# A change to a kernel

A Trainium2 kernel in Tile. Each change is traced through the code before it is run; then its result is given, and at the end why.

## The inputs

The reference program's inputs, by name, type and shape:

~~~text
x: float32 [16, 192, 32, 32]
L0_conv_ln_w: float32 [192]
L0_conv_ln_b: float32 [192]
L0_conv_w_up: float32 [192, 768]
L0_conv_b_up: float32 [768]
L0_conv_conv_k: float32 [384, 4]
L0_conv_conv_b: float32 [384]
L0_conv_w_q: float32 [384, 384]
L0_conv_w_k: float32 [384, 384]
L0_conv_w_i: float32 [1152, 12]
L0_conv_b_i: float32 [12]
L0_conv_w_f: float32 [1152, 12]
L0_conv_b_f: float32 [12]
L0_conv_skip: float32 [384]
L0_conv_mh_w: float32 [384]
L0_conv_mh_b: float32 [384]
L0_conv_w_down: float32 [384, 192]
L0_conv_b_down: float32 [192]
L0_conv_w_lin: float32 [192, 192]
L0_conv_b_lin: float32 [192]
L0_conv_conv2_w: float32 [192, 192, 3, 3]
L0_conv_conv2_b: float32 [192]
L0_conv_bn_g: float32 [192]
L0_conv_bn_b: float32 [192]
L1_conv_norm_w: float32 [192]
L1_conv_norm_b: float32 [192]
L1_conv_skip_scale: float32 [1]
L1_conv_in_proj_w: float32 [768, 192]
L1_conv_conv_w: float32 [384, 4]
L1_conv_conv_b: float32 [384]
L1_conv_x_proj_w: float32 [44, 384]
L1_conv_dt_proj_w: float32 [384, 12]
L1_conv_dt_proj_b: float32 [384]
L1_conv_A_log: float32 [384, 16]
L1_conv_D: float32 [384]
L1_conv_out_proj_w: float32 [192, 384]
L1_conv_proj_w: float32 [192, 192]
L1_conv_proj_b: float32 [192]
L2_conv_w: float32 [192, 1, 3, 3]
L2_conv_b: float32 [192]
L2_conv_gamma: float32 [192]
L2_conv_beta: float32 [192]
L3_conv_W_in: float32 [192, 768]
L3_conv_b_in: float32 [768]
L3_conv_conv_w: float32 [384, 1, 4, 4]
L3_conv_conv_b: float32 [384]
L3_conv_x_proj_w: float32 [4, 44, 384]
L3_conv_dt_proj_w: float32 [4, 384, 12]
L3_conv_dt_proj_b: float32 [4, 384]
L3_conv_A_log: float32 [4, 384, 16]
L3_conv_Ds: float32 [4, 384]
L3_conv_ln_g: float32 [384]
L3_conv_ln_b: float32 [384]
L3_conv_W_out: float32 [384, 192]
L3_conv_b_out: float32 [192]
L3_conv_dw_w: float32 [192, 1, 3, 3]
L3_conv_dw_b: float32 [192]
L3_conv_bn_g: float32 [192]
L3_conv_bn_b: float32 [192]
L3_conv_bn_mean: float32 [192]
L3_conv_bn_var: float32 [192]
L3_conv_pw_w: float32 [192, 192]
L3_conv_pw_b: float32 [192]
L3_conv_r_w: float32 [2, 192]
L3_conv_r_b: float32 [2]
~~~

## The kernel

This version passes the check below. Parts that the changes do not touch are left out, as marked.

~~~python
import math
import numpy as np
import concourse.bacc as bacc
import concourse.bass as bass
import concourse.tile as tile
from concourse import mybir
from concourse.bass_utils import run_bass_kernel_spmd
F32 = mybir.dt.float32
AF = mybir.ActivationFunctionType
ALU = mybir.AluOpType
AX = mybir.AxisListType
PSUM = bass.MemoryType.PSUM
DRAM = bass.MemoryType.DRAM
ADD, SUB, MUL, MAX, MIN, POW = ALU.add, ALU.subtract, ALU.mult, ALU.max, ALU.min, ALU.pow
C = 192
HP = 96
DI = 384
S = 1024
W = 32
NH, DH = 12, 32
NS, RK = 16, 12
XD = RK + 2 * NS
U = 512
# ... lines 24 to 26 left out
class Pack:
    def __init__(self, parts):
        self.parts, self.cols, self.at = parts, [], {}
    def add(self, name, a):
        a = np.asarray(a, np.float32)
        self.at[name] = (sum(c.shape[1] for c in self.cols), a.shape[1])
        self.cols.append(a)
# ... lines 34 to 75 left out
def lay_out(a):
# ... lines 77 to 147 left out
    arrays = {k: np.ascontiguousarray(v) for k, v in arrays.items()}
    return arrays, p96.at, p128.at, const.at, const0.at
# ... lines 150 to 176 stand in the diff
class Chunk:
    def __init__(self, unit, c, g):
        self.unit, self.c, self.g = unit, c, g
        self.tok = slice(c * 128, c * 128 + 128)
class Unit:
    def __init__(self, b, half, colmajor, rev, carry_in, carry_out):
        self.b, self.half, self.colmajor, self.rev = b, half, colmajor, rev
        self.carry_in, self.carry_out = carry_in, carry_out
        self.c, self.diag, self.ready = {}, {}, False
class Program:
    def __init__(self, tc, ins, out, at):
        self.tc, self.nc, self.ins, self.out = tc, tc.nc, ins, out
        self.at96, self.at128, self.atc, self.atc0 = at
        self.nb = ins["x"].shape[0]
# ... lines 191 to 193 left out
    def v128(self, name, i=0, n=1):
        o = self.at128[name][0]
        return self.p128[:, o + i : o + i + n]
    def k(self, name, parts=128):
        o, n = self.atc[name]
        return self.const[:parts, o : o + n]
# ... lines 200 to 212 left out
    def run(self):
        tc, nc = self.tc, self.nc
        with tc.tile_pool(name="const", bufs=1) as cp, tc.tile_pool(name="scratch", bufs=1, space=DRAM) as dp:
# ... lines 216 to 220 left out
            self.y2 = dp.tile([self.nb, HP, 2, S], F32, name="y2")
# ... lines 222 to 224 left out
            self.sz3 = dp.tile([2, 2, 128, 3, 512], F32, name="sz3")
            self.bn0 = cp.tile([HP, 2, 2], F32, name="bn0")
            self.bn2 = cp.tile([HP, 2, 2], F32, name="bn2")
# ... lines 228 to 242 left out
    def group_norm(self, pool, psum, x):
        nc = self.nc
        st = pool.tile([HP, 2, 2, 6], F32, name="gnst")
        mv = pool.tile([HP, 2, 2], F32, name="gnmv")
        for m in range(2):
# ... lines 248 to 253 stand in the diff
        nc.vector.tensor_copy(mean, ps[:HP, :2])
        d = pool.tile([HP, 2], F32, name="gnd")
        nc.vector.tensor_tensor(d, mv[:, :, 0], mean, SUB)
# ... lines 257 to 267 stand in the diff
        mean = psum.tile([128, 512], F32, name="mm")
        for i, x in enumerate(xs):
# ... lines 270 to 275 stand in the diff
            nc.scalar.activation(sq[:p, :n], o, AF.Square)
            nc.tensor.matmul(var[:p, :n], ones, sq[:p, :n], start=i == 0, stop=i == len(xs) - 1)
        nc.scalar.activation(var[:p, :n], var[:p, :n], AF.Ln, bias=self.k("eps", p))
# ... lines 279 to 284 stand in the diff
            tc.tile_pool(name="w0", bufs=1) as wp,
            tc.tile_pool(name="s0", bufs=2) as sp,
            tc.tile_pool(name="b0", bufs=2) as bp,
            tc.tile_pool(name="d0", bufs=3, space=DRAM) as dp,
            tc.tile_pool(name="ps0", bufs=2, space=PSUM) as psum,
        ):
            self.layer0_weights(wp, bp, psum)
            self.stats = wp.tile([HP, 2, 2 * self.nb, 6], F32, name="stats")
            self.unit, self.image = {}, {}
            n = self.nb * S // 128
            side = Side()
            for i in range(1, self.nb * S // U):
                side.add("front", self.layer0_front(i, sp, bp, dp, psum), NCH * i - 3.9, NCH * i - 1.2)
            for b in range(self.nb - 1):
                for j in range(4):
                    at = 8 * b + 9.2 + 1.9 * j
                    side.add("conv", self.layer0_conv2(b, j, bp, psum), at, at + 1.9)
            finish(self.layer0_front(0, sp, bp, dp, psum))
# ... lines 303 to 305 left out
            finish(self.layer0_scores(chunks[0], bp, psum))
# ... lines 307 to 324 left out
        ps = psum.tile([128, 512], F32, name="mm")
# ... lines 326 to 340 left out
            ps = psum.tile([128, 512], F32, name="mm")
# ... lines 342 to 356 left out
    def layer0_conv2(self, b, part, bp, psum):
# ... lines 358 to 360 left out
        ps = psum.tile([128, 512], F32, name="conv", bufs=1)
        for t in range(9):
            for k in range(2):
                r0 = 16 * i + t // 3
                nc.tensor.matmul(
                    ps[:HP], self.w_c2[:, k, t, m * HP : (m + 1) * HP],
                    yp[:, k, r0 : r0 + 16, t % 3 : t % 3 + W],
# ... lines 368 to 371 left out
        nc.scalar.activation(y, ps[:HP], AF.Identity, bias=self.v96("0conv2_b", m))
        nc.vector.bn_stats(self.stats[:, m, 2 * b + i], y)
        nc.sync.dma_start(self.y0[b, :, m, i * 512 : (i + 1) * 512], y)
    def layer0_front(self, i, sp, bp, dp, psum):
# ... lines 376 to 378 left out
        carry = None if first else self.unit[i - 1]
        if first:
# ... lines 381 to 397 stand in the diff
            nc.gpsimd.memset(xin[:, :, 0:3], 0.0)
        else:
            nc.gpsimd.tensor_copy(xin[:, :, 0:3], carry["xin"][:, :, U : U + 3])
        xact = bp.tile([128, 3, U], F32, name="xact")
        sz = bp.tile([128, 3, U], F32, name="sz")
        for t in range(6):
            ps = psum.tile([128, 512], F32, name="mm")
            for m in range(2):
                nc.tensor.matmul(ps, self.w_up[:, m, t * 128 : (t + 1) * 128], xn[:, m], start=m == 0, stop=m == 1)
            if t < 3:
                nc.scalar.activation(xin[:, t, 3:], ps, AF.Identity, bias=self.b_up[:, t : t + 1])
            else:
                nc.scalar.activation(sz[:, t - 3], ps, AF.Identity, bias=self.b_up[:, t : t + 1])
            yield
            if t < 3:
                cv = xact[:, t]
                nc.vector.tensor_scalar(
                    cv, xin[:, t, 0:U], self.v128("0conv_k", 4 * t), self.v128("0conv_b", t), MUL, ADD
                )
                for j in range(1, 4):
                    nc.vector.scalar_tensor_tensor(
                        cv, xin[:, t, j : j + U], self.v128("0conv_k", 4 * t + j), cv, MUL, ADD
# ... lines 420 to 422 left out
            ps = psum.tile([128, 512], F32, name="mm")
# ... lines 424 to 436 left out
        for w, name, scale in ((self.w_q, "q", 1.0), (self.w_k, "k", DH**-0.5)):
            o = unit[name] = bp.tile([128, 3, U], F32, name=name)
            for t in range(3):
                ps = psum.tile([128, 512], F32, name="mm")
# ... lines 441 to 463 left out
        ps = psum.tile([128, 512], F32, name="mm")
# ... lines 465 to 475 left out
        nc.scalar.activation(a, f, AF.Abs, bias=bf)
        nc.scalar.activation(a, a, AF.Exp, scale=-1.0)
        nc.scalar.activation(a, a, AF.Ln, bias=self.k("one", NH))
# ... lines 479 to 507 left out
        ps = psum.tile([128, 512], F32, name="mm")
# ... lines 509 to 540 left out
        ps = psum.tile([128, 512], F32, name="mm")
# ... lines 542 to 545 left out
        ps = psum.tile([128, 512], F32, name="mm")
# ... lines 547 to 552 left out
    def layer0_step(self, g, n, chunks, sp, bp, psum):
        nc = self.nc
        k, new = chunks.get(g), None
# ... lines 556 to 559 left out
        if k:
            ev = k.e.rearrange("p (i j) t -> p j i t", j=4)
            p = []
            for j in range(4):
                p.append(bp.tile([128, 3, 128], F32, name="p", bufs=3))
# ... lines 565 to 567 left out
            if g + 1 < n:
                i, c = divmod(g + 1, NCH)
                new = chunks[g + 1] = Chunk(self.unit[i], c, g + 1)
# ... lines 571 to 576 left out
                it = psum.tile([128, 512], F32, name="mm")
# ... lines 578 to 607 left out
    def layer0_state(self, k, vr, last, bp, psum):
        nc = self.nc
        ps = psum.tile([128, 512], F32, name="mm")
# ... lines 611 to 615 left out
        new = k.state = bp.tile([128, 3, 132], F32, name="state")
# ... lines 617 to 625 left out
    def layer0_norm(self, k, h, sp, bp):
        nc = self.nc
        x = h[:, :, :DH]
        mean = sp.tile([128, NH], F32, name="mhm")
# ... lines 630 to 642 left out
        nc.scalar.activation(var, var, AF.Exp, scale=-0.5)
# ... lines 644 to 649 left out
        ps = psum.tile([128, 512], F32, name="mm")
# ... lines 651 to 657 left out
        nc.gpsimd.tensor_tensor(ht, ht, k.unit["xs"][:, :, k.tok], ADD)
    def layer0_down(self, unit, psum):
# ... lines 660 to 662 left out
        rows = U // W
        for m in range(2):
            ps = psum.tile([128, 512], F32, name="mm")
# ... lines 666 to 669 left out
            nc.vector.scalar_tensor_tensor(
                yp[:, m, 1 + rows * u : 1 + rows * (u + 1), 1 : 1 + W],
                ps[:HP].rearrange("p (a b) -> p a b", b=W), self.v96("0b_down", m),
                unit["xl"][:, m].rearrange("p (a b) -> p a b", b=W), ADD, ADD,
            )
    def scan_rows(self, seen, w_x, n, bp, dp, psum):
# ... lines 676 to 678 left out
        ps = psum.tile([128, 512], F32, name="mm")
        for t in range(3):
            nc.tensor.matmul(ps[:m], w_x[t], seen[:, t], start=t == 0, stop=t == 2)
        dbl = bp.tile([m, 512], F32, name="dbl", bufs=n)
        nc.scalar.activation(dbl, ps[:m], AF.Identity, bias=self.k("ones_row", m))
# ... lines 684 to 690 stand in the diff
        bt = bp.tile([128, 4, n, NS], F32, name="bt", bufs=4)
# ... lines 692 to 698 stand in the diff
        ident = self.k("ident")
        dbl, row, bt = rows
# ... lines 701 to 703 left out
        for t in range(3):
            ps = psum.tile([128, 512], F32, name="mm")
            nc.tensor.matmul(ps, w_dt[:, t * 128 : (t + 1) * 128], dbl, start=True, stop=True)
            e = bp.tile([128, 512], F32, name="lnsq", bufs=1)
# ... lines 708 to 714 stand in the diff
            o = slice(j * 512, (j + 1) * 512)
            if new:
                rows = xc[:, :, 512 * u.half : 512 * u.half + 512]
                ps = psum.tile([128, 512], F32, name="mm")
# ... lines 719 to 722 left out
            ps = psum.tile([128, 512], F32, name="mm")
            for i in range(4):
# ... lines 725 to 731 stand in the diff
        ident = self.k("ident")
        steps = [(u, n) for u in units for n in range(NS)]
        xbt, xb, da, h = {}, {}, {}, {}
        last = []
        def in_order(ins):
            if last:
                self.tc.add_manual_dep(
                    ins.ins, last.pop(), mybir.DependencyInfo(mybir.DependencyClass.NoSync, mybir.DependencyReason.DATA)
                )
            last.append(ins.ins.name)
        def times_b(i):
            if i >= len(steps):
                return
            u, n = steps[i]
            assert u.ready
            t = xbt[i] = bp.tile([128, 3, DI], F32, name="xbt")
            for c in range(3):
                nc.scalar.activation(t[:, c], u.ut[:, c], AF.Copy, scale=u.bt[:, c, n : n + 1])
            c_n = u.c[n] = bp.tile([128, 512], F32, name="cb", bufs=4)
            nc.sync.dma_start(c_n, u.row[n : n + 1, :].partition_broadcast(128))
        def diagonals(i):
            if i >= len(steps):
# ... lines 754 to 788 left out
        def times_c(i):
            u, n = steps[i]
            if u.carry_out is not None:
                end = 0 if u.rev else 511
                nc.gpsimd.tensor_copy(u.carry_out[:, n], h[i][:, :, end])
            nc.gpsimd.tensor_tensor(h[i], h[i], u.c.pop(n)[:, None, :].to_broadcast([128, 3, 512]), MUL)
        def total(i, part):
# ... lines 796 to 833 left out
        ps = psum.tile([128, 512], F32, name="mm")
# ... lines 835 to 839 left out
    def layer12(self):
        tc = self.tc
        with (
            tc.tile_pool(name="w1", bufs=1) as wp,
            tc.tile_pool(name="s1", bufs=2) as sp,
            tc.tile_pool(name="b1", bufs=2) as bp,
            tc.tile_pool(name="d1", bufs=3, space=DRAM) as dp,
            tc.tile_pool(name="ps1", bufs=2, space=PSUM) as psum,
        ):
            self.layer1_weights(wp, dp, psum)
            self.rep = 18 * (W + 2), 6
            self.stats = wp.tile([HP, 2, 2 * self.nb, 6], F32, name="stats")
            self.image = {b: {} for b in range(self.nb)}
            side, units = Side(), []
            w_x = [self.w_x[:, t] for t in range(3)]
            def prep(u):
                xt = bp.tile([128, 4, DI], F32, name="xtok", bufs=1)
                xc = self.image[u.b]["xc"]
                rows = yield from self.scan_rows(xc[:, :, 512 * u.half : 512 * u.half + 512], w_x, 1, bp, dp, psum)
                yield from self.scan_prep(u, rows, 0, xc, xt, True, self.w_dt, bp, psum)
            carry = [wp.tile([128, NS, 3], F32, name=f"carry{i}") for i in range(2)]
            for b in range(self.nb):
                for half in range(2):
                    c = carry[b % 2]
                    u = Unit(b, half, False, False, c if half else None, None if half else c)
                    u.neg_a = lambda t, n: self.neg_a[:, t * NS + n : t * NS + n + 1]
                    u.finish = lambda y, u=u: self.layer1_sum(u, y, bp)
# ... lines 867 to 883 stand in the diff
            finish(self.layer1_conv(0, bp, psum))
            finish(prep(units[0]))
# ... lines 886 to 892 stand in the diff
        self.nc.scalar.copy(t.rearrange("p c d -> p (c d)"), y)
    def layer1_gated(self, u, bp, psum):
        nc = self.nc
        im = self.image[u.b]
        h = slice(512 * u.half, 512 * u.half + 512)
        for t in range(3):
            ps = self.untranspose(u.y, t, psum)
# ... lines 900 to 906 stand in the diff
        self.nc.gpsimd.tensor_tensor(
# ... lines 908 to 910 left out
    def replicas(self, bp, src, at, taps, n):
        tiles = []
        pitch = src.shape[1]
        for g in range(src.shape[0] // 32):
            t = bp.tile([128, self.rep[0]], F32, name="rep", bufs=self.rep[1])
            rows = bass.AP(src.tensor, src.offset + 32 * g * pitch + at, [[pitch, 32], [1, taps], [1, n]])
            self.nc.sync.dma_start(t[: 32 * taps, :n], rows)
            tiles.append(t[: 32 * taps])
        return tiles
    def depthwise(self, ps, blocks, reps, side):
        width = W + side - 1
        for r in range(side):
            for g, rep in enumerate(reps):
                seen = rep[:, : (15 + side) * width].rearrange("p (a b) -> p a b", b=width)[:, r : r + 16, :W]
                self.nc.tensor.matmul(
# ... lines 926 to 932 stand in the diff
        t = wp.tile([p, m_tiles], F32, name=name)
        ps = psum.tile([128, 512], F32, name="mm")
# ... lines 935 to 939 left out
        if bias is None:
            nc.vector.tensor_copy(t, ps[:p, :m_tiles])
        else:
            nc.vector.tensor_tensor(t, ps[:p, :m_tiles], bias, ADD)
# ... lines 944 to 946 left out
    def layer1_weights(self, wp, dp, psum):
# ... lines 948 to 952 left out
        self.w_proj = self.load(wp, "w1_proj", [HP, 2, C])
        self.b_in = self.fold_norm(wp, psum, self.w_in, 6, None, None, "1norm_w", "1norm_b", "b_in")
        self.b_proj = self.fold_norm(
            wp, psum, self.w_proj, 2, None, self.v96("1proj_b", 0, 2), "1norm_w", "1norm_b", "b_proj"
        )
        self.neg_a = wp.tile([128, 3 * NS], F32, name="neg_a")
        nc.scalar.activation(self.neg_a, self.v128("1A_log", 0, 3 * NS), AF.Exp)
        nc.vector.tensor_scalar(self.neg_a, self.neg_a, -1.0, None, MUL)
        self.t_conv = self.tap_blocks(wp, "t_conv", self.v128("1conv_r", 0, 12))
        self.t_dw = self.tap_blocks(wp, "t_dw", self.v96("2w_r", 0, 18))
        self.xin = [[dp.tile([128, 3 + S], F32, name=f"xin{i}{t}", bufs=1) for t in range(3)] for i in range(2)]
# ... lines 964 to 967 left out
        t = wp.tile([HP, 2, W + 2, W + 2], F32, name="xpad")
        nc.gpsimd.memset(t, 0.0)
        self.xpad = t
    def layer1_front(self, b, sp, bp, psum):
        nc = self.nc
        x = bp.tile([HP, 2, S], F32, name="x1", bufs=1)
# ... lines 974 to 1002 stand in the diff
                for m in range(2):
                    nc.tensor.matmul(
                        ps, self.w_in[:, m, t * 128 : (t + 1) * 128], xn[:, m, h], start=m == 0, stop=m == 1
                    )
# ... lines 1007 to 1013 stand in the diff
        xc = self.image[b]["xc"] = bp.tile([128, 3, S], F32, name="xc")
# ... lines 1015 to 1022 stand in the diff
                        ps[32 * g : 32 * g + 32], self.t_conv[:, 4 * t + g], rep[:, :512],
                        start=True, stop=True, skip_group_check=True,
                    )
                nc.vector.tensor_scalar(xc[:, t, h], ps, self.v128("1conv_b", t), None, ADD)
                yield
        self.silu(xc)
        yield
    def silu(self, x):
        self.nc.scalar.activation(x, x, AF.Silu)
        self.tc.keep_in_program_order(self.nc.scalar.preload_act_table_set(LNEXP))
    def layer1_gate(self, b, bp, psum):
        nc = self.nc
        xn = self.image[b]["xn"]
        assert b == 0 or "sz" not in self.image[b - 1]
        sz = bp.tile([128, 3, S], F32, name="sz", bufs=1)
        self.image[b]["sz"] = sz
        for t in range(3):
            for h in halves():
                ps = psum.tile([128, 512], F32, name="mm")
                for m in range(2):
                    nc.tensor.matmul(
# ... lines 1044 to 1050 stand in the diff
        nc = self.nc
# ... lines 1052 to 1058 stand in the diff
                for t in range(3):
                    nc.tensor.matmul(
                        ps[:HP], self.w_out[:, t, m * HP : (m + 1) * HP], sz[:, t, h], start=t == 0, stop=t == 2
                    )
# ... lines 1063 to 1117 stand in the diff
            tc.tile_pool(name="w3", bufs=1) as wp,
            tc.tile_pool(name="s3", bufs=2) as sp,
            tc.tile_pool(name="b3", bufs=2) as bp,
            tc.tile_pool(name="d3", bufs=3, space=DRAM) as dp,
            tc.tile_pool(name="ps3", bufs=2, space=PSUM) as psum,
        ):
            self.layer3_weights(wp, bp, dp)
            self.rep = 19 * (W + 3), 4
            self.image = {}
            side, units = Side(), []
            carry = [wp.tile([128, NS, 3], F32, name=f"carry{i}") for i in range(2)]
            for b in range(self.nb):
                for k in (0, 2, 1, 3):
                    rev = k >= 2
                    for j in range(2):
                        c = carry[len(units) // 2 % 2]
# ... lines 1134 to 1136 left out
                        u.finish = lambda y, u=u: self.layer3_sum(u, y, bp)
                        units.append(u)
            def prep(u):
                im = self.image[u.b]
                pair, q = u.k % 2, u.k // 2
                if u.k < 2 and u.half == 0:
                    im["xtok"] = bp.tile([128, 8, DI], F32, name="xtok", bufs=1)
                    if u.k == 0:
                        im["xrows"] = dp.tile([S, DI], F32, name="xrows")
                    else:
                        for c in range(8):
                            self.nc.sync.dma_start(
                                im["xtok"][:, c],
                                im["xrows"].rearrange("(h w) d -> w h d", w=W)[4 * c : 4 * c + 4],
                            )
                xt = im["xtok"][:, 4 * u.half : 4 * u.half + 4]
                if u.k < 2:
                    seen = im["xc"].rearrange("p t (h w) -> p t w h" if u.colmajor else "p t (h w) -> p t h w", w=W)
                    im["rows", u.half] = yield from self.scan_rows(
                        seen[:, :, 16 * u.half : 16 * u.half + 16, :],
                        [self.w_x[:, t, pair] for t in range(3)], 2, bp, dp, psum,
                    )
                yield from self.scan_prep(
                    u, im["rows", u.half], q, im["xc"], xt, u.k == 0,
                    self.w_dt[64 * q : 64 * q + XD + 1, pair], bp, psum,
                )
                if u.k == 0:
                    self.nc.sync.dma_start(
                        im["xrows"][512 * u.half : 512 * u.half + 512].rearrange("(c p) d -> p c d", p=128), xt
                    )
            for b in range(self.nb):
                at = 8 * NS * b
# ... lines 1169 to 1178 stand in the diff
                if b + 1 < self.nb:
                    side.add("prep", prep(units[8 * b + 8]), at + 114, at + 125)
            finish(self.layer3_front(0, sp, bp, dp, psum))
            finish(self.layer3_xc(0, bp, dp, psum))
            finish(prep(units[0]))
            self.scan_run(units, side, bp, psum)
            finish(self.layer3_columns(self.nb - 1, bp, psum))
            finish(self.layer3_tail(self.nb - 1, bp, psum))
    def layer3_sum(self, u, y, bp):
        im = self.image[u.b]
        if u.k < 2 and u.half == 0:
            im["sum"] = bp.tile([128, 8, DI], F32, name="ysum", bufs=1)
        t = im["sum"][:, 4 * u.half : 4 * u.half + 4].rearrange("p c d -> p (c d)")
# ... lines 1192 to 1195 left out
    def layer3_rows(self, b, bp, psum):
        im = self.image[b]
        v = im["v"] = bp.tile([128, 3, S], F32, name="v", bufs=1)
        for t in range(3):
            for i, h in enumerate(halves()):
                ps = self.untranspose(im["sum"][:, 4 * i : 4 * i + 4], t, psum)
# ... lines 1202 to 1205 left out
    def layer3_columns(self, b, bp, psum):
        im = self.image[b]
# ... lines 1208 to 1214 left out
    def layer3_weights(self, wp, bp, dp):
# ... lines 1216 to 1226 left out
        nc.vector.tensor_reduce(self.ds, self.v128("3Ds", 0, 12).rearrange("p (t k) -> p t k", k=4), AX.X, ADD)
        self.t_conv = dp.tile([3, 128, 16, 32], F32, name="t_conv3", bufs=1)
        for t in range(3):
            blocks = self.tap_blocks(bp, "taps", self.v128("3conv_r", 16 * t, 16), bufs=1)
# ... lines 1231 to 1240 left out
        self.xin = wp.tile([128, W + 3, W + 3], F32, name="xin3")
        nc.gpsimd.memset(self.xin, 0.0)
        self.xpad = wp.tile([HP, 2, W + 2, W + 2], F32, name="xpad3")
        nc.gpsimd.memset(self.xpad, 0.0)
    def layer3_front(self, b, sp, bp, dp, psum):
        nc = self.nc
        xpad = self.xpad
        x = bp.tile([HP, 2, S], F32, name="x3", bufs=1)
        nc.sync.dma_start(x, self.x2[b])
# ... lines 1250 to 1288 stand in the diff
                    nc.tensor.matmul(
                        ps[:HP], self.w_pw[:, k, m * HP : (m + 1) * HP], l[:, k], start=k == 0, stop=k == 1
# ... lines 1291 to 1313 stand in the diff
        xc = self.image[b]["xc"] = bp.tile([128, 3, S], F32, name="xc", bufs=1)
        scratch = {}
        def project(t):
            for i in range(2):
                ps = psum.tile([128, 512], F32, name="mm")
                for m in range(2):
                    nc.tensor.matmul(
                        ps, self.w_in[:, m, t * 128 : (t + 1) * 128],
                        xpad[:, m, 1 + 16 * i : 17 + 16 * i, 1 : 1 + W], start=m == 0, stop=m == 1,
                    )
                nc.scalar.activation(
# ... lines 1325 to 1348 stand in the diff
        nc = self.nc
        im = self.image.pop(b)
        wts, v = im["wts"], im["v"]
        for i, h in enumerate(halves()):
# ... lines 1353 to 1367 stand in the diff
                nc.sync.dma_start(x, self.x3[b, :, m, h])
                ps = psum.tile([128, 512], F32, name="mm")
                for t in range(3):
                    nc.tensor.matmul(
                        ps[:HP], self.w_out[:, t, m * HP : (m + 1) * HP], v[:, t, h], start=t == 0, stop=t == 2
# ... lines 1373 to 1379 stand in the diff
        xm = sp.tile([HP, 2], F32, name="xm")
        nc.vector.tensor_tensor(xm, d, r, MUL)
        for m in range(2):
            wide = sp.tile([HP, HP], F32, name="wide", bufs=1)
            nc.vector.tensor_copy(wide, xm[:, m : m + 1].to_broadcast([HP, HP]))
            nc.tensor.matmul(ps[:HP, :2], wide, self.v96("3r_w", 2 * m, 2), start=m == 0, stop=m == 1)
        e = sp.tile([HP, 2], F32, name="re")
        nc.vector.tensor_tensor(e, ps[:HP, :2], self.v96("3r_b", 0, 2), ADD)
        top = sp.tile([HP, 1], F32, name="rt")
        nc.vector.tensor_tensor(top, e[:, 0:1], e[:, 1:2], MAX)
        nc.vector.tensor_scalar(e, e, top, None, SUB)
        nc.scalar.activation(e, e, AF.Exp)
        nc.vector.tensor_tensor(top, e[:, 0:1], e[:, 1:2], ADD)
        nc.vector.reciprocal(top, top)
        nc.vector.tensor_scalar(e, e, top, None, MUL)
        return e
def kernel(**inputs):
    inputs = {k: np.asarray(v) for k, v in inputs.items()}
    arrays, *at = lay_out(inputs)
    nc = bacc.Bacc("TRN2", target_bir_lowering=False, num_devices=1)
    ins = {
        k: nc.dram_tensor(k, a.shape, mybir.dt.from_np(a.dtype), kind="ExternalInput").ap()
# ... lines 1402 to 1407 left out
    got = run_bass_kernel_spmd(nc, [arrays], core_ids=[0])
    return np.asarray(got.results[0]["out"]).reshape(shape)
~~~

## The check

Each version is built for the chip and then run in the instruction-level simulator with its race detector on. The run must end, and the outputs must be finite and agree with the reference within bounds. A version can fail by a data race, a semaphore race, a deadlock, NaN or inf, wrong values, a read of memory that it has not written, or a refusal by the build. The simulator fills memory that was never written with NaN and refuses most reads of bytes that still belong to an earlier tile. Tile gives a tile its slot at its first write; tiles of one tag take their slots in the order in which the code first writes them, while other ready work may be reordered; a deadlock over slots is found when the kernel is built. The race detector takes semaphore waits and drains, with what follows from them, as order. Queue order serves between TensorE's matmuls and transposes, except in the row-tile case below; on another engine it does not order a compute instruction's write after an earlier compute instruction's read, whatever the distance. It also counts as data races, when nothing orders them, two engines on one PSUM bank and 32-partition quadrant, reads included; two matmuls from different row tiles of one tiling mode into one bank and quadrant; and two Pool instructions in which different Q7 cores both read or both write the same 16 partitions, the cores being counted from each operand's start partition. A wait on an engine's compute instruction covers its earlier compute instructions. Most reads of SBUF or PSUM bytes last written under another tensor's name are refused, padding included.

## Change 1, to the kernel above

~~~diff
--- before.py
+++ after.py
@@ -150,27 +150,36 @@
 def halves(n=S, step=512):
     return [slice(i, i + step) for i in range(0, n, step)]
 def finish(steps):
-    for _ in steps:
-        pass
+    while True:
+        try:
+            next(steps)
+        except StopIteration as end:
+            return end.value
+class Wait:
+    def __init__(self, steps):
+        self.steps = steps
 class Side:
-    def __init__(self):
-        self.tasks, self.counts = [], {}
+    def __init__(self, total=24):
+        self.tasks, self.totals, self.total = [], {}, total
     def add(self, kind, steps, start, end):
-        self.tasks.append([kind, steps, start, end, 0])
+        self.tasks.append([kind, steps, start, end, 0, start])
     def tick(self, now):
         for task in self.tasks:
-            kind, steps, start, end, done = task
+            kind, steps, start, end, done, ready = task
             if now < start:
                 continue
-            share = self.counts.get(kind, 24) * (now - start) / (end - start)
-            while now >= end or task[4] < share:
+            share = self.totals.get(kind, self.total) * (now - start) / (end - start)
+            while now >= end or (task[4] < share and now >= task[5]):
                 try:
-                    next(steps)
+                    got = next(steps)
                 except StopIteration:
-                    self.counts[kind] = task[4] + 1
+                    self.totals[kind] = task[4] + 1
                     task[0] = None
                     break
-                task[4] += 1
+                if isinstance(got, Wait):
+                    task[5] = now + got.steps
+                else:
+                    task[4] += 1 if got is None else got
         self.tasks = [t for t in self.tasks if t[0] is not None]
     def close(self):
         self.tick(float("inf"))
@@ -248,6 +257,7 @@
             for i, h in enumerate(halves()):
                 nc.vector.bn_stats(st[:, m, i], x[:, m, h])
             nc.vector.bn_aggr(mv[:, m], st[:, m].rearrange("p a b -> p (a b)"))
+            yield 1
         ps = psum.tile([128, 512], F32, name="mm")
         nc.tensor.matmul(ps[:HP, :2], self.k("group", HP), mv[:, :, 0], start=True, stop=True)
         mean = pool.tile([HP, 2], F32, name="gnmean")
@@ -257,11 +267,13 @@
         q = pool.tile([HP, 2], F32, name="gnq")
         nc.vector.tensor_tensor(q, d, d, MUL)
         nc.vector.tensor_tensor(q, q, mv[:, :, 1], ADD)
+        yield 1
         ps = psum.tile([128, 512], F32, name="mm")
         nc.tensor.matmul(ps[:HP, :2], self.k("group", HP), q, start=True, stop=True)
         r = pool.tile([HP, 2], F32, name="gnr")
         nc.vector.tensor_scalar(r, ps[:HP, :2], EPS, None, ADD)
         self.pow_mhalf(r)
+        yield 1
         return mean, r, d
     def layer_norm(self, pool, psum, xs, outs, ones, p, n):
         nc = self.nc
@@ -270,6 +282,7 @@
             nc.tensor.matmul(mean[:p, :n], ones, x, start=i == 0, stop=i == len(xs) - 1)
         for x, o in zip(xs, outs):
             nc.vector.tensor_tensor(o, x, mean[:p, :n], SUB)
+        yield len(xs)
         var = psum.tile([128, 512], F32, name="mm")
         for i, o in enumerate(outs):
             sq = pool.tile([128, 512], F32, name="lnsq", bufs=1)
@@ -279,6 +292,7 @@
         nc.scalar.activation(var[:p, :n], var[:p, :n], AF.Exp, scale=-0.5)
         for o in outs:
             nc.vector.tensor_tensor(o, o, var[:p, :n], MUL)
+        yield len(xs)
     def layer0(self):
         tc = self.tc
         with (
@@ -381,17 +395,17 @@
             x = self.image[b] = bp.tile([HP, 2, S], F32, name="x", bufs=1)
             nc.sync.dma_start(x, self.ins["x"][b].rearrange("(m p) t -> p m t", p=HP))
             yield
-            mean, r, _ = self.group_norm(sp, psum, x)
+            mean, r, _ = finish(self.group_norm(sp, psum, x))
             for m in range(2):
                 nc.vector.tensor_scalar(x[:, m], x[:, m], mean[:, m : m + 1], r[:, m : m + 1], SUB, MUL)
             yield
         x = self.image[b]
         tok = slice(u * U, (u + 1) * U)
         xn = bp.tile([HP, 2, U], F32, name="xn", bufs=1)
-        self.layer_norm(
+        finish(self.layer_norm(
             bp, psum, [x[:, m, tok] for m in range(2)], [xn[:, m] for m in range(2)],
             self.k("ones192", HP), HP, U,
-        )
+        ))
         yield
         xin = bp.tile([128, 3, U + 3], F32, name="xin")
         if first:
@@ -684,7 +698,7 @@
         row = dp.tile([n, NS, 512], F32, name="row", bufs=5)
         for q in range(n):
             nc.sync.dma_start(row[q], dbl[64 * q + RK + NS : 64 * q + XD])
-        yield
+        yield 2.6
         ps = psum.tile([128, 4, 128], F32, name="mm")
         for c in range(4):
             nc.tensor.transpose(ps[:, c, :m], dbl[:, c * 128 : (c + 1) * 128], ident[:m, :m])
@@ -692,7 +706,7 @@
         nc.vector.tensor_copy(
             bt, ps.rearrange("p c (q r) -> p c q r", r=64)[:, :, :n, RK : RK + NS]
         )
-        yield
+        yield 0.5
         return dbl, row, bt
     def scan_prep(self, u, rows, q, xc, xt, new, w_dt, bp, psum):
         nc = self.nc
@@ -708,7 +722,7 @@
             nc.scalar.activation(e, ps, AF.Exp)
             nc.scalar.activation(e, e, AF.Ln, bias=self.k("one"))
             nc.vector.scalar_tensor_tensor(u.dt[:, t], e, 20.0, ps, MIN, MAX)
-            yield
+            yield 1
         u.ut = bp.tile([128, 4, DI], F32, name="ut")
         flat, xflat = u.ut.rearrange("p c d -> p (c d)"), xt.rearrange("p c d -> p (c d)")
         for j in range(3):
@@ -725,7 +739,7 @@
                 c, t = divmod(4 * j + i, 3)
                 nc.tensor.transpose(ps[:, i * 128 : (i + 1) * 128], u.dt[:, t, c * 128 : (c + 1) * 128], ident)
             nc.vector.tensor_tensor(flat[:, o], xflat[:, o], ps, MUL)
-            yield
+            yield 1.3 if new else 0.8
         u.ready = True
     def scan_run(self, units, side, bp, psum):
         nc = self.nc
@@ -867,17 +881,20 @@
                     units.append(u)
             for b in range(self.nb):
                 at = 2 * NS * b
+                side.add("prep", prep(units[2 * b + 1]), at + 1, at + 13)
                 if b:
-                    side.add("gate", self.layer1_gated(units[2 * b - 1], bp, psum), at + 2, at + 4)
-                    side.add("out", self.layer1_out(b - 1, bp, psum), at + 4, at + 6)
-                side.add("prep", prep(units[2 * b + 1]), at + 1, at + 13)
-                side.add("silu", self.layer1_gate(b, bp, psum), at + 6, at + 10)
+                    side.add("gate", self.layer1_gated(units[2 * b - 1], bp, psum), at + 2, at + 3.5)
+                    side.add("out", self.layer1_out(b - 1, bp, psum), at + 3.5, at + 8)
+                side.add("silu", self.layer1_gate(b, bp, psum), at + 8, at + 12.5)
+                if b + 1 < self.nb:
+                    side.add("front", self.layer1_front(b + 1, sp, bp, psum), at + 12.5, at + 20)
                 if b:
-                    side.add("tail", self.layer12_tail(b - 1, sp, bp, dp, psum), at + 6, at + 17)
+                    side.add("tail", self.layer1_tail(b - 1, sp, bp, dp, psum), at + 13.5, at + 25)
+                side.add("gate", self.layer1_gated(units[2 * b], bp, psum), at + 18, at + 21)
                 if b + 1 < self.nb:
-                    side.add("front", self.layer1_front(b + 1, sp, bp, psum), at + 10.5, at + 17)
-                    side.add("conv", self.layer1_conv(b + 1, bp, psum), at + 17, at + 26)
-                side.add("gate", self.layer1_gated(units[2 * b], bp, psum), at + 18, at + 22)
+                    side.add("conv", self.layer1_conv(b + 1, bp, psum), at + 20, at + 26)
+                if b:
+                    side.add("layer 2", self.layer2(b - 1, bp, psum), at + 25.5, at + 34)
                 if b + 1 < self.nb:
                     side.add("prep", prep(units[2 * b + 2]), at + 26, at + 30)
             finish(self.layer1_front(0, sp, bp, psum))
@@ -886,7 +903,8 @@
             self.scan_run(units, side, bp, psum)
             finish(self.layer1_gated(units[-1], bp, psum))
             finish(self.layer1_out(self.nb - 1, bp, psum))
-            finish(self.layer12_tail(self.nb - 1, sp, bp, dp, psum))
+            finish(self.layer1_tail(self.nb - 1, sp, bp, dp, psum))
+            finish(self.layer2(self.nb - 1, bp, psum))
             self.batch_norm(sp, "2gamma", "2beta", self.bn2)
     def layer1_sum(self, u, y, bp):
         t = u.y = bp.tile([128, 4, DI], F32, name="ysum", bufs=1)
@@ -900,7 +918,7 @@
             o = bp.tile([128, 512], F32, name="o")
             nc.vector.scalar_tensor_tensor(o, im["xc"][:, t, h], self.v128("1D", t), ps, MUL, ADD)
             nc.gpsimd.tensor_tensor(im["sz"][:, t, h], im["sz"][:, t, h], o, MUL)
-            yield
+            yield 1
     def tap_blocks(self, pool, name, vec, bufs=None):
         p, n = vec.shape
         t = pool.tile([p, n, 32], F32, name=name, bufs=bufs)
@@ -926,7 +944,7 @@
                     ps[32 * g : 32 * g + 32], blocks[:, g * side + r], seen,
                     start=r == 0, stop=r == side - 1, skip_group_check=True,
                 )
-            yield
+            yield 0.9
     def fold_norm(self, wp, psum, w, m_tiles, bias_in, bias, wname, bname, name):
         nc = self.nc
         p = w.shape[2] // m_tiles
@@ -974,29 +992,26 @@
         nc.sync.dma_start(x, self.ins["x"][b].rearrange("(m p) t -> p m t", p=HP))
         xf = bp.tile([HP, 2, S], F32, name="xf", bufs=1)
         nc.sync.dma_start(xf, self.y0[b])
-        yield
+        yield Wait(1)
         for m in range(2):
             for h in halves():
-                ps = psum.tile([128, 512], F32, name="mm")
-                nc.scalar.activation(
-                    xf[:, m, h], xf[:, m, h], AF.Identity, bias=self.bn0[:, m, 1:2], scale=self.bn0[:, m, 0:1]
-                )
-                nc.vector.scalar_tensor_tensor(ps[:HP], xf[:, m, h], 0.01, xf[:, m, h], MUL, MAX)
-                nc.vector.tensor_tensor(x[:, m, h], x[:, m, h], ps[:HP], ADD)
-            yield
+                v = xf[:, m, h]
+                nc.scalar.activation(v, v, AF.Identity, bias=self.bn0[:, m, 1:2], scale=self.bn0[:, m, 0:1])
+                nc.vector.scalar_tensor_tensor(v, v, 0.01, v, MUL, MAX)
+                nc.vector.tensor_tensor(x[:, m, h], x[:, m, h], v, ADD)
+                yield 0.5
         nc.sync.dma_start(self.x1[b], x)
-        mean, r, _ = self.group_norm(sp, psum, x)
+        mean, r, _ = yield from self.group_norm(sp, psum, x)
         for m in range(2):
             nc.vector.tensor_scalar(xf[:, m], x[:, m], mean[:, m : m + 1], r[:, m : m + 1], SUB, MUL)
         nc.sync.dma_start(self.xf1[b], xf)
-        yield
+        yield 1
         xn = x
         for h in halves():
-            self.layer_norm(
+            yield from self.layer_norm(
                 bp, psum, [xf[:, m, h] for m in range(2)], [xn[:, m, h] for m in range(2)],
                 self.k("ones192", HP), HP, 512,
             )
-            yield
         for t in range(3):
             for h in halves():
                 ps = psum.tile([128, 512], F32, name="mm")
@@ -1007,7 +1022,7 @@
                 o = bp.tile([128, 512], F32, name="o")
                 nc.scalar.activation(o, ps, AF.Identity, bias=self.b_in[:, t : t + 1])
                 nc.sync.dma_start(self.xin[b % 2][t][:, 3 + h.start : 3 + h.stop], o)
-                yield
+                yield 1.7
         self.image[b]["xn"] = xn
     def layer1_conv(self, b, bp, psum):
         nc = self.nc
@@ -1015,8 +1030,7 @@
         for t in range(3):
             for h in halves():
                 reps = self.replicas(bp, self.xin[b % 2][t], h.start, 4, 512)
-                for _ in range(8):
-                    yield
+                yield Wait(0.7)
                 ps = psum.tile([128, 512], F32, name="mm")
                 for g, rep in enumerate(reps):
                     nc.tensor.matmul(
@@ -1044,7 +1058,7 @@
                         ps, self.w_in[:, m, DI + t * 128 : DI + (t + 1) * 128], xn[:, m, h], start=m == 0, stop=m == 1
                     )
                 nc.vector.tensor_scalar(sz[:, t, h], ps, self.b_in[:, t + 3 : t + 4], None, ADD)
-                yield
+                yield 1.7
         self.silu(sz)
         yield
     def layer1_out(self, b, bp, psum):
@@ -1052,7 +1066,7 @@
         sz = self.image[b].pop("sz")
         x = self.image[b]["xt"] = bp.tile([HP, 2, S], F32, name="xt", bufs=1)
         nc.sync.dma_start(x, self.xf1[b])
-        yield
+        yield Wait(0.5)
         for h in halves():
             for m in range(2):
                 ps = psum.tile([128, 512], F32, name="mm")
@@ -1063,55 +1077,56 @@
                 nc.vector.scalar_tensor_tensor(
                     x[:, m, h], x[:, m, h], self.v96("1skip_scale"), ps[:HP], MUL, ADD
                 )
-                yield
-    def layer12_tail(self, b, sp, bp, dp, psum):
-        nc = self.nc
-        x = self.image.pop(b)["xt"]
+                yield 2.6
+    def layer1_tail(self, b, sp, bp, dp, psum):
+        nc = self.nc
+        x = self.image[b].pop("xt")
         for h in halves():
-            self.layer_norm(
+            yield from self.layer_norm(
                 bp, psum, [x[:, m, h] for m in range(2)], [x[:, m, h] for m in range(2)],
                 self.k("ones192", HP), HP, 512,
             )
-            yield
-            o = []
+            o, ps = [], []
             for m in range(2):
                 o.append(bp.tile([128, 512], F32, name="o"))
                 nc.sync.dma_start(o[m][:HP], self.x1[b, :, m, h])
+            yield Wait(0.5)
             for m in range(2):
-                ps = psum.tile([128, 512], F32, name="mm")
+                ps.append(psum.tile([128, 512], F32, name="mm"))
                 for k in range(2):
                     nc.tensor.matmul(
-                        ps[:HP], self.w_proj[:, k, m * HP : (m + 1) * HP], x[:, k, h], start=k == 0, stop=k == 1
+                        ps[m][:HP], self.w_proj[:, k, m * HP : (m + 1) * HP], x[:, k, h], start=k == 0, stop=k == 1
                     )
+            for m in range(2):
                 nc.vector.scalar_tensor_tensor(
-                    o[m][:HP], ps[:HP], self.b_proj[:, m : m + 1], o[m][:HP], ADD, ADD
-                )
-            yield
-            for m in range(2):
-                nc.vector.tensor_copy(x[:, m, h], o[m][:HP])
-            yield
+                    x[:, m, h], ps[m][:HP], self.b_proj[:, m : m + 1], o[m][:HP], ADD, ADD
+                )
+            yield 3.4
         nc.sync.dma_start(self.x2[b], x)
-        mean, r, _ = self.group_norm(sp, psum, x)
+        mean, r, _ = yield from self.group_norm(sp, psum, x)
         for m in range(2):
             nc.vector.tensor_scalar(
                 self.xpad[:, m, 1 : 1 + W, 1 : 1 + W], x[:, m].rearrange("p (a b) -> p a b", b=W),
                 mean[:, m : m + 1], r[:, m : m + 1], SUB, MUL,
             )
-        xr = dp.tile([2, HP, (W + 2) ** 2], F32, name="xr2")
+        xr = self.image[b]["xr"] = dp.tile([2, HP, (W + 2) ** 2], F32, name="xr2")
         nc.sync.dma_start(xr.rearrange("m p t -> p m t"), self.xpad.rearrange("p m a b -> p m (a b)"))
-        yield
+        yield 1
+    def layer2(self, b, bp, psum):
+        nc = self.nc
+        xr = self.image.pop(b)["xr"]
         for m in range(2):
             for i in range(2):
                 reps = self.replicas(bp, xr[m], 16 * i * (W + 2), 3, 18 * (W + 2) - 2)
-                for _ in range(6):
-                    yield
+                yield Wait(0.7)
                 ps = psum.tile([128, 512], F32, name="mm")
                 yield from self.depthwise(ps, self.t_dw[:, 9 * m : 9 * m + 9], reps, 3)
                 y2 = bp.tile([128, 512], F32, name="o")[:HP]
                 nc.scalar.activation(y2, ps[:HP], AF.Identity, bias=self.v96("2b", m))
+                yield 0.2
                 nc.vector.bn_stats(self.stats[:, m, 2 * b + i], y2)
                 nc.sync.dma_start(self.y2[b, :, m, i * 512 : (i + 1) * 512], y2)
-                yield
+                yield 0.2
     def layer3(self):
         tc = self.tc
         with (
@@ -1169,10 +1184,15 @@
                 if b:
                     side.add("columns", self.layer3_columns(b - 1, bp, psum), at + 2, at + 8)
                     side.add("tail", self.layer3_tail(b - 1, bp, psum), at + 8, at + 36)
+                else:
+                    side.add("local", self.layer3_local(0, sp, bp, psum), 3, 33)
+                    side.add("z", self.layer3_z(0, bp, psum), 5, 35)
                 for j in range(1, 8):
                     side.add("prep", prep(units[8 * b + j]), at + 16 * j - 14, at + 16 * j - 3)
                 if b + 1 < self.nb:
-                    side.add("front", self.layer3_front(b + 1, sp, bp, dp, psum), at + 37, at + 77)
+                    side.add("front", self.layer3_front(b + 1, sp, bp, dp, psum), at + 36.5, at + 45)
+                    side.add("local", self.layer3_local(b + 1, sp, bp, psum), at + 45, at + 77)
+                    side.add("z", self.layer3_z(b + 1, bp, psum), at + 46, at + 78)
                 side.add("rows", self.layer3_rows(b, bp, psum), at + 66, at + 74)
                 if b + 1 < self.nb:
                     side.add("xc", self.layer3_xc(b + 1, bp, dp, psum), at + 78, at + 112)
@@ -1250,39 +1270,43 @@
         for m in range(2):
             y2 = bp.tile([128, 3, 512], F32, name="tmp", bufs=1).rearrange("p a b -> p (a b)")[:HP, :S]
             nc.sync.dma_start(y2, self.y2[b, :, m])
-            yield
-            yield
+            yield Wait(0.7)
             for h in halves():
-                ps = psum.tile([128, 512], F32, name="mm")[:HP]
-                nc.scalar.activation(ps, y2[:, h], AF.Relu, bias=self.bn2[:, m, 1:2], scale=self.bn2[:, m, 0:1])
-                nc.vector.scalar_tensor_tensor(x[:, m, h], ps, 6.0, x[:, m, h], MIN, ADD)
-            yield
-        mean, r, d = self.group_norm(sp, psum, x)
+                nc.scalar.activation(
+                    y2[:, h], y2[:, h], AF.Relu, bias=self.bn2[:, m, 1:2], scale=self.bn2[:, m, 0:1]
+                )
+                nc.vector.scalar_tensor_tensor(x[:, m, h], y2[:, h], 6.0, x[:, m, h], MIN, ADD)
+                yield 1
+        mean, r, d = yield from self.group_norm(sp, psum, x)
         for m in range(2):
             nc.vector.tensor_scalar(
                 xpad[:, m, 1 : 1 + W, 1 : 1 + W], x[:, m].rearrange("p (a b) -> p a b", b=W),
                 mean[:, m : m + 1], r[:, m : m + 1], SUB, MUL,
             )
-        yield
+        yield 1
         xr = dp.tile([2, HP, (W + 2) ** 2], F32, name="xr2")
         nc.sync.dma_start(xr.rearrange("m p t -> p m t"), xpad.rearrange("p m a b -> p m (a b)"))
-        wts = self.router(sp, psum, d, r)
+        self.image[b] = {"x": x, "xr": xr, "d": d, "r": r}
+    def layer3_local(self, b, sp, bp, psum):
+        nc = self.nc
+        im = self.image[b]
+        x, xr = im.pop("x"), im.pop("xr")
+        wts = im["wts"] = self.router(sp, psum, im.pop("d"), im.pop("r"))
         wb = sp.tile([HP, 2], F32, name="wb")
         nc.vector.tensor_scalar(wb, self.v96("3b_out", 0, 2), wts[:, 0:1], None, MUL)
         nc.vector.scalar_tensor_tensor(wb, self.v96("3pw_b", 0, 2), wts[:, 1:2], wb, MUL, ADD)
-        yield
+        yield 0.5
         for i, h in enumerate(halves()):
             l = bp.tile([128, 3, 512], F32, name="tmp", bufs=1)[:HP]
             for m in range(2):
                 reps = self.replicas(bp, xr[m], 16 * i * (W + 2), 3, 18 * (W + 2) - 2)
-                for _ in range(6):
-                    yield
+                yield Wait(1.5)
                 ps = psum.tile([128, 512], F32, name="mm")
                 yield from self.depthwise(ps, self.t_dw[:, 9 * m : 9 * m + 9], reps, 3)
                 nc.scalar.activation(
                     l[:, m], ps[:HP], AF.Relu, bias=self.l_bn[:, 1, m : m + 1], scale=self.l_bn[:, 0, m : m + 1]
                 )
-                yield
+                yield 0.2
             for m in range(2):
                 ps = psum.tile([128, 512], F32, name="mm")
                 for k in range(2):
@@ -1291,23 +1315,22 @@
                     )
                 nc.scalar.activation(ps[:HP], ps[:HP], AF.Identity, bias=wb[:, m : m + 1], scale=wts[:, 1:2])
                 nc.vector.tensor_tensor(x[:, m, h], x[:, m, h], ps[:HP], ADD)
-                yield
+                yield 1.7
         nc.sync.dma_start(self.x3[b], x)
+    def layer3_z(self, b, bp, psum):
+        nc = self.nc
         for i in range(2):
-            sz = bp.tile([128, 3, 512], F32, name="tmp", bufs=1)
             for t in range(3):
                 ps = psum.tile([128, 512], F32, name="mm")
                 for m in range(2):
                     nc.tensor.matmul(
                         ps, self.w_in[:, m, DI + t * 128 : DI + (t + 1) * 128],
-                        xpad[:, m, 1 + 16 * i : 17 + 16 * i, 1 : 1 + W], start=m == 0, stop=m == 1,
+                        self.xpad[:, m, 1 + 16 * i : 17 + 16 * i, 1 : 1 + W], start=m == 0, stop=m == 1,
                     )
-                nc.vector.tensor_scalar(sz[:, t], ps, self.v128("3b_in", t + 3), None, ADD)
-                yield
-            self.silu(sz)
-            nc.sync.dma_start(self.sz3[b % 2, i], sz)
-            yield
-        self.image[b] = {"wts": wts}
+                z = bp.tile([128, 512], F32, name="xt")
+                nc.vector.tensor_scalar(z, ps, self.v128("3b_in", t + 3), None, ADD)
+                nc.sync.dma_start(self.sz3[b % 2, i, :, t], z)
+                yield 1.7
     def layer3_xc(self, b, bp, dp, psum):
         nc = self.nc
         xpad, xin = self.xpad, self.xin
@@ -1325,24 +1348,24 @@
                     xin[:, 1 + 16 * i : 17 + 16 * i, 1 : 1 + W], ps.rearrange("p (a b) -> p a b", b=W),
                     AF.Identity, bias=self.v128("3b_in", t),
                 )
-                yield
+                yield 1.7
             scratch[t] = dp.tile([128, (W + 3) ** 2], F32, name="xr")
             nc.sync.dma_start(scratch[t], xin.rearrange("p a b -> p (a b)"))
         yield from project(0)
+        yield Wait(0.7)
         for t in range(3):
             blocks = bp.tile([128, 16, 32], F32, name="taps", bufs=1)
             nc.sync.dma_start(blocks, self.t_conv[t])
             for i, h in enumerate(halves()):
                 reps = self.replicas(bp, scratch[t], 16 * i * (W + 3), 4, 19 * (W + 3) - 3)
-                yield
                 if i == 0 and t < 2:
                     yield from project(t + 1)
-                for _ in range(7 if i == 0 and t < 2 else 9):
-                    yield
+                else:
+                    yield Wait(1.8)
                 ps = psum.tile([128, 512], F32, name="mm")
                 yield from self.depthwise(ps, blocks, reps, 4)
                 nc.vector.tensor_scalar(xc[:, t, h], ps, self.v128("3conv_b", t), None, ADD)
-                yield
+                yield 0.2
         self.silu(xc)
         yield
     def layer3_tail(self, b, bp, psum):
@@ -1353,15 +1376,15 @@
             sz = bp.tile([128, 3, 512], F32, name="tmp", bufs=1)
             nc.sync.dma_start(sz, self.sz3[b % 2, i])
             vs = [v[:, t, h] for t in range(3)]
-            self.layer_norm(bp, psum, vs, vs, self.k("ones384"), 128, 512)
-            yield
+            yield from self.layer_norm(bp, psum, vs, vs, self.k("ones384"), 128, 512)
+            self.silu(sz)
             for t in range(3):
                 nc.scalar.activation(
                     v[:, t, h], v[:, t, h], AF.Identity, bias=self.v128("3ln_b", t), scale=self.v128("3ln_g", t)
                 )
-            yield
+                yield 0.4
             nc.gpsimd.tensor_tensor(v[:, :, h], v[:, :, h], sz, MUL)
-            yield
+            yield 0.4
         for m in range(2):
             for h in halves():
                 x = bp.tile([HP, 512], F32, name="xt")
@@ -1373,7 +1396,7 @@
                     )
                 nc.vector.scalar_tensor_tensor(x, ps[:HP], wts[:, 0:1], x, MUL, ADD)
                 nc.sync.dma_start(self.out[b, m * HP : (m + 1) * HP, h], x)
-                yield
+                yield 2.6
     def router(self, sp, psum, d, r):
         nc = self.nc
         ps = psum.tile([128, 512], F32, name="mm")
~~~

### Trace

1. Diff in order.
   - `finish` returns a generator's value. `Side.tick` gains weights and `Wait`.
   - `group_norm` and `layer_norm` become generators; layer0 wraps them in `finish`.
   - Scan and conv yields get weights.
   - layer12: new task times, and `layer12_tail` splits into `layer1_tail` and `layer2`, joined by `image[b]["xr"]`.
   - `layer1_front`: SBUF `v` replaces a PSUM temporary.
   - `layer1_tail`: two `o` tiles are held over `yield Wait(0.5)`, then two `mm` tiles.
   - `layer2`: `y2` (tag `o`) is held over a yield.
   - layer3: `front` splits into `front`, `local` and `z`; `sz3` holds pre-silu values, with silu in the tail; z goes through tag `xt`; there are new Waits.

2. Generators. Every printed caller uses `finish(...)` or `yield from`, and `return mean, r, d` arrives through `StopIteration.value`. Does a PSUM tile in `layer_norm` live across a yield? `mean` is last read by the SUB before `yield len(xs)`, and `var` is created afterwards. In `group_norm` each `ps` is read before the next yield. Closed.

3. layer12 order within an image, `at = 32*b`: out ends +8 and silu starts +8; silu ends +12.5 and front starts +12.5; front ends +20 and conv starts +20; tail ends +25 and layer2 starts +25.5. On a shared tick the list runs the earlier task first, and `now >= end` drains it. So `sz` (bufs=1), `x1`/`xn` (bufs=1), `xin` and `image[b]["xr"]` are consumed before replacement and written before being read. `image.pop(b)` in `layer2` follows the last use of `image[b-1]` by silu's assertion. Closed by list order.

4. `rep`, bufs=6: conv holds 4 (128/32) and layer2 wants 3 (96/32) around +25.5. The seventh DMA needs a conv replica freed by conv's matmuls. Those need one `mm`, and depthwise's first write (r=0, g=0) needs only its first replica. Conv can therefore proceed. No cycle here.

5. `layer1_tail` arithmetic. Both matmul pairs now read `x[:, k, h]` before either STT writes `x[:, m, h]`, so no overwrite precedes a read. `o[m][:HP]`, `ps[m]` and `x` are legal VectorE operands: one PSUM tensor input each.

6. Slots in the same function. `o.append(bp.tile([128, 512], F32, name="o"))` runs twice in pool b1, `bufs=2`. Both are written by DMA, so both `o` slots are taken. Then comes `yield Wait(0.5)`, and only afterwards `ps.append(psum.tile(... name="mm"))`, in ps1, bufs=2. The `o` slots are freed only by the STT that reads `ps[m]`.
   Other tasks hold the opposite order: `layer1_front` writes an `mm` and then `nc.scalar.activation(o, ps, ...)`; `layer1_gated` takes `untranspose(...)` in PSUM (its likely tag is `mm`, from line 834) and then STT into `o`.
   If two such pieces are emitted inside the Wait, their two `mm` tiles fill both slots, and their readers need an `o`. The tail's `mm` is later in tag order and needs a slot. Each side waits for the other. Can two pieces fall in the window?

7. Tail at b=1, times relative to `at`. No "tail" total is recorded yet, so 24 applies over 11.5 units: 2.087 per unit. The yields are 2, 2, 3.4, 2, 2, 3.4. The first half allocates `o` when share > 4, about 15.42, and resumes after about 15.92. The second half allocates when share > 11.4, about 18.96, and resumes after about 19.46.

8. Front at b=1 (it exists if `b + 1 < self.nb`). The earlier run recorded 2 + 4 + 1 + 8 + 6*1.7 = 25.2, plus 1 = 26.2, over 7.5: 3.493 per unit. The projection pieces fall at counts 15, 16.7, 18.4, 20.1, 21.8 and 23.5, so at about 16.8, 17.3, 17.8, 18.3, 18.7 and 19.23. None is in the first window; the last is in the second.

9. Gate at b=1, +18 to +21. The recorded total is 3 + 1 = 4: 1.333 per unit. Pieces come when share exceeds 0, 1, 2: just after 18, 18.75, 19.5. The tick grid is in left-out lines, so several are tried.
   - Quarter ticks: at 18.75 the share is 1.0 and `1 < 1.0` is false. At 19.0 the tail (earlier in the list) allocates its `o` pair, then gate emits piece 2. At 19.25 front's share is 23.58 > 23.5 and it emits its last piece. The tail resumes at 19.5. Two pieces are inside.
   - Half ticks: gate piece 2 at 19.0 after the tail; front piece at 19.5, ahead of the tail in the list. Two inside.
   - Third ticks: gate at 19.0, front at 19.33, tail at 19.67. Two inside.
   - Whole ticks: at 19 the tail allocates, then gate emits pieces 1 and 2. Two inside, even without front.
   - Fifth ticks: gate at 18.8 precedes the tail; only one piece falls inside. That grid escapes.

10. Does scheduler freedom break the cycle? `o` first writes keep code order: tail, tail, gate, front. `mm` first writes keep gate, front, tail. Gate's STT and front's activation need an `o`; the tail's STT needs the tail's matmul, which needs an `mm`. Reordering other ready work frees neither tag. The old code allocated `o` and `mm` with no yield between them, so that hold is new.

11. At b=2 the tail total becomes 20.8 and the second allocation moves to about 19.8, after gate's and front's last `o`. So b=1 is the exposed place. With only two images there is no front at b=1, and half or quarter ticks leave one piece. The input list gives `x` 16 images, so there are more than two.

12. layer3. `tmp` (bufs=1): the tail ends 36 and front starts 36.5; front ends 45 and local starts 45, listed later. `x3`, `xpad` and `xr` follow the same order, and `wts` is set by local (end +77) before the next tail at +8. z writes every `sz3[b % 2, i, :, t]` before the tail loads it, and `self.silu(sz)` follows. `y2[:, h]` in place is plain SBUF. These close.

13. Weighing. Data flow, operands and names hold up. The one fault found is the crossed hold of `o` and `mm` in `layer1_tail` at b=1, which several plausible tick grids make certain; the build would find it as a deadlock over slots. The hidden tick grid leaves room for a pass. The forecast is a deadlock.

Verdict before the run: it deadlocks (chance of passing: 36 in 100).

### Result

The version deadlocked.

~~~text
DeadlockException: Deadlock detected!
Tile xt_23692 (needed by I-23693, InstDMACopy from kernel.py::1068) is waiting for a slot of tag 'xt' (without tag= or offset=, a tile's tag is its name) of pool 'b1' (bufs=1); all of that tag's slots are held by xt_21645.
Tile x1_24213 (needed by I-24214, InstDMACopy from kernel.py::992) is waiting for a slot of tag 'x1' (without tag= or offset=, a tile's tag is its name) of pool 'b1' (bufs=1); all of that tag's slots are held by x1_22166.
Tile xf_26262 (needed by I-26263, InstDMACopy from kernel.py::994) is waiting for a slot of tag 'xf' (without tag= or offset=, a tile's tag is its name) of pool 'b1' (bufs=1); all of that tag's slots are held by xf_24215.
Tile rep_22763 (needed by I-22764, InstDMACopy from kernel.py::935) is waiting for a slot of tag 'rep' (without tag= or offset=, a tile's tag is its name) of pool 'b1' (bufs=6); all of that tag's slots are held by rep_22708, rep_22710, rep_22712, rep_22714, rep_22759, rep_22761.
Tile o_22644 (needed by I-22645, InstActivation from kernel.py::1023) is waiting for a slot of tag 'o' (without tag= or offset=, a tile's tag is its name) of pool 'b1' (bufs=2); all of that tag's slots are held by o_22624, o_22626.
Tile mm_22662 (needed by I-22663, InstMatmult from kernel.py::1097) is waiting for a slot of tag 'mm' (without tag= or offset=, a tile's tag is its name) of pool 'ps1' (bufs=2); all of that tag's slots are held by mm_22641, mm_22659.
If the tiles on a line above must be live at the same time, raise bufs= for their tag or give some of them another tag.
  line 1429, in kernel: with tile.TileContext(nc) as tc:
~~~

## Trying a fix

Step 6 found it, except that one foreign piece suffices. `o_22624` and `o_22626` are the tail's; `o_22644` waits, so front's `mm_22641` stays. The tail holds `mm_22659` and lacks `mm_22662`, whose matmuls must precede both STTs. The repair must remove the yield between those `o` and `mm` writes.

~~~diff
--- before.py
+++ after.py
@@ -1091,5 +1091,4 @@
                 o.append(bp.tile([128, 512], F32, name="o"))
                 nc.sync.dma_start(o[m][:HP], self.x1[b, :, m, h])
-            yield Wait(0.5)
             for m in range(2):
                 ps.append(psum.tile([128, 512], F32, name="mm"))
~~~

No other task can now come between the tail's `o` and `mm` writes, so every earlier `mm` reader has its `o` ahead of the tail's pair. The reordered matmuls and the STTs into `x` stay, and no space is added. `layer2` holds an `mm` before its `o`, but runs from +25.5 to +34, outside the tail. The `xt`, `x1`, `xf` and `rep` lines look downstream. Left risk: layer3's new tasks, or a race the build had hidden. Chance of passing: 77 in 100.

The patched version passed the check.

The run confirms that without the yield the build gets past slot allocation and the whole check passes, layer3 included; the patched version was not run on a chip. The patch cures the fault. The try's claim about "every earlier `mm` reader" rests in part on left-out lines, such as `untranspose` and parts of `scan_run`. The patch gives up the 0.5 step that the change put between the `x1` loads and the projection. "The repair must remove the yield" is too strong: yielding before the `o` loads would also keep the two tags' first writes together.

## Why change 1 failed

A tag's slots go out in the code order of first writes, as the check's text says. A generator that yields between the first writes of two tags lets another task take them in the opposite order.

Trace step 5's order of reads and writes sets the count: the first `scalar_tensor_tensor` writes `x[:, 0, h]`, which the `ps[1]` matmuls still have to read, so `ps[0]` keeps its slot until `ps[1]` has one.

Before the change there was no yield there, and each result went into `o[m]`, so one `mm` at a time was enough.

On a chip. The build stops while the instructions are being ordered, so no program exists and nothing reaches a chip.

The trace in hindsight. Step 6 decided it: the `o` pair is held over the new yield while front takes `mm` before `o`. Its count was wrong. "If two such pieces are emitted" should be one: the tail's own `mm_22659` holds the other slot. Step 5 saw that both matmul pairs precede either STT, but missed that this makes the tail need two `mm` slots.

Step 9 repeats the error: on the grid of fifths, "That grid escapes" is false, since the one piece inside suffices; so is step 11's use of "leave one piece" as an escape. Steps 9 and 10 also put a gate piece ahead of front's in the gap. The message shows none there: the first `o` to wait after the tail's pair is front's `o_22644`. The totals 26.2 and 20.8 recount correctly.

Steps 9 and 11 guessed the unseen tick grid. A front piece inside the tail implies at least three images. Step 12's layer3 closings were beyond the reach of the first run; the patched version passes with those lines unchanged.

To carry over. When a yield is put between first writes of two pool tags in interleaved generator tasks, check whether another task takes the tags in the opposite order, and count the slots each side must hold at once, including those kept by a later overwrite of an operand.
